# A change to a kernel

A Trainium2 kernel in raw Bass. Each change is traced through the code before it is run; then its result is given, and at the end why.

## The inputs

From the reference program:

~~~python
kernel_name = 'mk_decoder_preln_d1_seqx_r4_39f440'
~~~

The reference program's inputs, by name, type and shape:

~~~text
x: float32 [16, 128, 256]
ctx_1024: float32 [16, 128, 256]
L0_attn_W_qkv: float32 [256, 768]
L0_attn_W_proj: float32 [256, 256]
L0_attn_b_proj: float32 [256]
L0_attn_lambda_q1: float32 [8]
L0_attn_lambda_k1: float32 [8]
L0_attn_lambda_q2: float32 [8]
L0_attn_lambda_k2: float32 [8]
L0_attn_subln_w: float32 [16]
L0_xattn_Wq: float32 [256, 256]
L0_xattn_bq: float32 [256]
L0_xattn_Wk: float32 [256, 256]
L0_xattn_bk: float32 [256]
L0_xattn_Wv: float32 [256, 256]
L0_xattn_bv: float32 [256]
L0_xattn_Wf: float32 [256, 256]
L0_xattn_bf: float32 [256]
L0_ffn_router_w: float32 [256, 16]
L0_ffn_expert_bias: float32 [16]
L0_ffn_shared_w1: float32 [1, 256, 1024]
L0_ffn_shared_w2: float32 [1, 256, 1024]
L0_ffn_shared_w3: float32 [1, 1024, 256]
L0_ffn_routed_w1: float32 [16, 256, 256]
L0_ffn_routed_w2: float32 [16, 256, 256]
L0_ffn_routed_w3: float32 [16, 256, 256]
~~~

## The kernel

This version passes the check below. Parts that the changes do not touch are left out, as marked.

~~~python
from contextlib import ExitStack
import numpy as np
import concourse.bass as bass
from concourse import mybir
ALU = mybir.AluOpType
ACT = mybir.ActivationFunctionType
F32 = mybir.dt.float32
BF16 = mybir.dt.bfloat16
I32 = mybir.dt.int32
U32 = mybir.dt.uint32
AX_X = mybir.AxisListType.X
ds = bass.ds
P = 128
NB, D = 16, 256
T = NB * P
KT = D // P
H, HD = 16, 8
VD = 2 * HD
VP = 32
LAMBDA_INIT = 0.8 - 0.6 * float(np.exp(-0.3 * 12))
EPS = 1e-5
FLT_MAX = float(np.finfo(np.float32).max)
SQ_MAX = (FLT_MAX / VD) ** 0.5 * (1 - 2.0 ** -20)
SUM_MAX = FLT_MAX / VD ** 2
TEMPERATURE = 8.0
NE, RH, SH = 16, 256, 1024
NT = 2 * T // P + NE
ZT, EL = 4, 4
CB = 4
NC = NB // CB
CT = CB * P
PAIRS = [(0, 0), (1, 1), (0, 2), (0, 1), (1, 0), (2, 0)]
Q_RUNS = [(0, 0, 2), (2, 0, 1), (3, 0, 3)]
K_RUNS = [(0, 0, 3), (3, 1, 1), (4, 0, 1), (5, 0, 1)]
FETCHES = len(Q_RUNS) + len(K_RUNS) + 1
HU = H // 2
MU = 2 * HU
UNITS, LEAD = 4, 3
STEPS = 2 * NB
KQ = len(PAIRS) * HD
KM = KQ + 3
FS = SH // P
class Own:
    def __init__(self, eng, sem):
        self.eng, self.sem, self.n = eng, sem, 0
    def mark(self, ins):
        ins.then_inc(self.sem, 1)
        self.n += 1
    def settle(self):
        self.eng.wait_ge(self.sem, self.n)
def decoder_layer(nc, x, ctx_1024, W_qkv, W_proj, b_proj, lq1, lk1, lq2, lk2, subln_w,
# ... lines 52 to 54 left out
    with es:
        def sb(name, shape, dt=F32, stack=es):
            return stack.enter_context(nc.sbuf_tensor(name, shape, dt))
        def sem(name):
            return es.enter_context(nc.semaphore(name))
        ps = es.enter_context(nc.psum_tensor("ps", [P, 8, 512], F32))
        X = sb("X", [P, NB, D])
        ident = sb("ident", [P, P])
# ... lines 63 to 65 left out
        minus_half = sb("minus_half", [P, 64])
        bq_c = sb("bq_c", [P, KT])
        bk_c = sb("bk_c", [P, KT])
        sub_c = sb("sub_c", [P, 1])
        lam = sb("lam", [P, 4, HD])
        lw = sb("lw", [P, 8])
        neg_lam = sb("neg_lam", [P, 1])
# ... lines 73 to 86 left out
        norm = Norm("", sb, 0)
        xT = norm.xT
        p2 = ExitStack()
        Wp = sb("Wp", [P, 2, D], F32, p2)
        WT = {n: sb("WT" + n, [P, KT, D], F32, p2) for n in ("q", "k", "v", "f")}
        Cx = sb("Cx", [P, NB, D], F32, p2)
        bp_b = sb("bp_b", [P, D], F32, p2)
        bv_b = sb("bv_b", [P, D], F32, p2)
        bf_b = sb("bf_b", [P, D], F32, p2)
        zero = sb("zero", [P, D], F32, p2)
        fits = sb("fits", [P, CB * 16], F32, p2)
# ... lines 98 to 104 left out
        Wraw = sb("Wraw", [P, 4, KT, D], F32, p1)
        s2 = ExitStack()
        Qp, Kp = ([sb(f"pack_{n}{u}", [P, MU, 2 * P], BF16, s2) for u in range(UNITS)] for n in "qk")
# ... lines 108 to 113 left out
        OT = sb("OT", [P, 2, 512], F32, s2)
# ... lines 115 to 124 left out
        def wt(name, shape):
            return wts.enter_context(nc.sbuf_tensor(name, shape, F32, side="right"))
# ... lines 127 to 129 left out
        XN = wt("XN", [P, NB, D])
# ... lines 131 to 134 left out
        s3 = ExitStack()
        On = sb("On", [P, CB * 16, VD], F32, s3)
        oT = sb("oT", [P, CB, 2, P], F32, s3)
        xc = sb("xc", [P, CB, D], F32, s3)
        cT = sb("cT", [P, KT, CT], F32, s3)
        qT = sb("qT", [P, KT, CT], F32, s3)
        kT = sb("kT", [P, KT, CT], F32, s3)
        vp = sb("vp", [P, CB, D], F32, s3)
        nm = sb("nm", [P, CB], F32, s3)
        den = sb("den", [P, CB], F32, s3)
        pr_ = sb("pr_", [P, CB, P], F32, s3)
        pT = sb("pT", [P, CB, P], F32, s3)
        coT = sb("coT", [P, CB, KT * P], F32, s3)
        fo = xc
        s3.close()
        p2.close()
# ... lines 151 to 165 left out
        both = sb("both", [P, NB, NE], F32, sr)
        before = sb("before", [P, NB + 1, NE], F32, sr)
        back = sb("back", [P, NE], F32, sr)
        ones = sb("ones", [P, P], F32, sr)
        earlier = sb("earlier", [P, P], F32, sr)
# ... lines 171 to 188 left out
        V = Own(nc.vector, sem("vector_order"))
        G = Own(nc.gpsimd, sem("gpsimd_order"))
        x_in = [sem(f"x_in{c}") for c in range(NC)]
        W_in, later_in, ctx_in = sem("W_qkv_in"), sem("later_in"), sem("ctx_in")
# ... lines 193 to 201 left out
        m_put = [sem(f"max_put{q}") for q in range(4)]
        s_done, exped, valued, pv_done, o_turned, inverted, weighed, combined = (
            sem(n) for n in ("s_done", "exped", "valued", "pv_done", "o_turned", "inverted", "weighed", "combined"))
        wt_turned, wt_put, lam_summed, lam_exped, lam_made, wp_made = (
            sem(n) for n in ("wt_turned", "wt_put", "lam_summed", "lam_exped", "lam_made", "wp_made"))
        o_clipped, o_squared, o_summed, o_eps, o_scaled, bp_added, o_normed = (
            sem(n) for n in ("o_clipped", "o_squared", "o_summed", "o_eps", "o_scaled", "bp_added", "o_normed"))
        ctx_copied, ctx_turned, cT_put, keys_made, kT_put, vals_made, vp_put, o_made = (
            sem(n) for n in ("ctx_copied", "ctx_turned", "cT_put", "keys_made", "kT_put", "vals_made", "vp_put", "o_made"))
        x_added, ctx_added, q_made, qT_put, s_made, nm_made, p_exped, p_normed, p_turned, pT_put = (
            sem(n) for n in ("x_added", "ctx_added", "q_made", "qT_put", "s_made", "nm_made", "p_exped", "p_normed",
                             "p_turned", "pT_put"))
        co_made, coT_put, f_made, fo_put, gelued, x_done = (
            sem(n) for n in ("co_made", "coT_put", "f_made", "fo_put", "gelued", "x_done"))
        zeroed, xT_stored, XN_put = sem("x_slots_zeroed"), sem("xT_stored"), sem("XN_put")
        logits_made, logits_put, sigmoided = sem("logits_made"), sem("logits_put"), sem("sigmoided")
        xT_in = [sem(f"xT_in{c}") for c in range(NC)]
# ... lines 219 to 231 left out
        LATER_WEIGHTS, LATER = 16 * (n_later - UNITS), 16 * n_later
        CLEARED_V, CLEARED_G = 6, 5
        def rows(t, c):
            return t[:, c * CB:(c + 1) * CB, :]
        def attn_of(c):
            return Ob[:, c * CB:(c + 1) * CB, :, :, :, :].rearrange("p b a k i d -> p (b a k i) d")
        def wide2(v):
            return v[:, :].unsqueeze(1).to_broadcast([P, 2, D])
        def wide(v):
            return v[:, :].unsqueeze(1).to_broadcast([P, NB, NE])
        def per_token(v):
            return v.unsqueeze(2).to_broadcast([P, NB, NE])
        def flat(v):
            return v[:, :, :].rearrange("p j e -> p (j e)")
        def tensor_program():
            t = nc.tensor
            def turn(N, n):
                for j in range(CB):
                    t.wait_ge(N.normed, CB * n + j + 1)
                    if n and j == 0:
                        t.wait_ge(N.put, 2 * n)
                    for k in range(KT):
                        lo = (j % 2 * KT + k) * P
                        r = t.transpose(ps[:, N.bank + j // 2, lo:lo + P], N.xn[:, j, k * P:(k + 1) * P], ident[:, :])
                    if j % 2:
                        r.then_inc(N.turned, 1)
            def qkv(c):
                t.wait_ge(norm.put, 2 * (c + 1))
                for f in range(4):
                    if c:
                        t.wait_ge(rests, 4 * (c - 1) + f + 1)
                    for k in range(KT):
                        r = t.matmul(ps[:, 2 + f, :], Wqk[:, k, f, :, :].rearrange("p d m -> p (d m)"), xT[:, k, :],
                                     start=(k == 0), stop=(k == KT - 1))
                    r.then_inc(qk_made, 1)
                for j in range(CB):
                    if c or j >= 2:
                        t.wait_ge(vt_put, CB * c + j - 1)
                    for k in range(KT):
                        r = t.matmul(ps[:, 6 + j % 2, 0:D], xT[:, k, j * P:(j + 1) * P], Wqkv[:, k, 2 * D:3 * D],
                                     start=(k == 0), stop=(k == KT - 1))
                    r.then_inc(v_made, 1)
            def scores(s, g):
                u, lo, n = s // 2 % UNITS, (s % 2) * P, 4 * s + g
                if g == 0:
                    t.wait_ge(packed[u], 16 * FETCHES * (s // 2 // UNITS + 1))
                if n >= 2:
                    t.wait_ge(maxed, n - 1)
                for m in range(4):
                    r = t.matmul(ps[:, g % 2, m * P:(m + 1) * P], Qp[u][0:KM, 4 * g + m, lo:lo + P],
                                 Kp[u][0:KM, 4 * g + m, lo:lo + P], start=True, stop=True)
                r.then_inc(scored, 1)
            def turn_max(s):
                t.wait_ge(parted, s + 1)
                if s:
                    t.wait_ge(m_copied, s)
                t.transpose(ps[:, 7, 0:P // 2].bitcast(BF16), mpart[:, s % 4, :], identb[:, :]).then_inc(m_turned, 1)
            def exps(s, g):
# ... lines 290 to 294 left out
                for hh in range(2):
                    for m in range(2):
                        k = m * HU + 2 * g + hh
                        r = t.matmul(ps[:, 2 + g % 2, (2 * hh + m) * P:(2 * hh + m + 1) * P],
                                     Kp[u][0:KM, k, lo:lo + P], Qp[u][0:KM, k, lo:lo + P], start=True, stop=True)
                r.then_inc(s_done, 1)
            def pv(s, a):
                t.wait_ge(exped, 4 * s + 2 * a + 2)
                t.wait_ge(valued, s + 1)
                if s >= 2:
                    t.wait_ge(o_turned, s - 1)
                for h in range(4):
                    r = t.matmul(ps[VP * h:VP * (h + 1), 5 + s % 2, a * 2 * P:(a + 1) * 2 * P],
                                 Vs[:, s % 4, 4 * a + h, :],
                                 prob[:, (s % 2) * 4 + 2 * a + h // 2, h % 2 * 2 * P:(h % 2 + 1) * 2 * P],
                                 start=True, stop=True, tile_position=(0, VP * h))
                r.then_inc(pv_done, 1)
            def turn_weights():
                t.wait_ge(later_in, LATER)
                for i in range(4):
                    if i == 3:
                        t.wait_ge(wt_put, 3)
                    for e in range(KT):
                        for k in range(KT):
                            r = t.transpose(ps[:, 4 + i % 3, k * D + e * P:k * D + (e + 1) * P],
                                            Wraw[:, i, e, k * P:(k + 1) * P], ident[:, :])
                    r.then_inc(wt_turned, 1)
                t.wait_ge(wt_put, 4)
            def turn_context(c):
                t.wait_ge(ctx_copied, c + 1)
                for j in range(CB):
                    for k in range(KT):
                        lo = (j % 2 * KT + k) * P
                        r = t.transpose(ps[:, 6 + j // 2, lo:lo + P], xc[:, j, k * P:(k + 1) * P], ident[:, :])
                    if j % 2:
                        r.then_inc(ctx_turned, 1)
            def project_keys(c):
                t.wait_ge(cT_put, 2 * (c + 1))
                for e in range(KT):
                    for k in range(KT):
                        r = t.matmul(ps[:, 2 + e, :], WT["k"][:, k, e * P:(e + 1) * P], cT[:, k, :],
                                     start=(k == 0), stop=(k == KT - 1))
                    r.then_inc(keys_made, 1)
            def project_queries(c):
                t.wait_ge(norm.put, 2 * (NC + c + 1))
                if c:
                    t.wait_ge(fo_put, 2 * c)
                for e in range(KT):
                    for k in range(KT):
                        r = t.matmul(ps[:, 4 + e, :], WT["q"][:, k, e * P:(e + 1) * P], xT[:, k, :],
                                     start=(k == 0), stop=(k == KT - 1))
                    r.then_inc(q_made, 1)
            def project_values(c):
                t.wait_ge(kT_put, 2 * (c + 1))
                for j in range(CB):
                    for k in range(KT):
                        r = t.matmul(ps[:, 2 + j // 2, j % 2 * D:(j % 2 + 1) * D], cT[:, k, j * P:(j + 1) * P],
                                     WT["v"][:, k, :], start=(k == 0), stop=(k == KT - 1))
                    if j % 2:
                        r.then_inc(vals_made, 1)
            def project_o(c):
                t.wait_ge(vp_put, 2 * (c + 1))
                t.wait_ge(o_normed, c + 1)
                for j in range(CB):
                    for a in range(2):
                        r = t.matmul(ps[:, 2 + j // 2, j % 2 * D:(j % 2 + 1) * D], oT[:, j, a, :], Wp[:, a, :],
                                     start=(a == 0), stop=(a == 1))
                    if j % 2:
                        r.then_inc(o_made, 1)
            def route_logits(c, bank):
                t.wait_ge(norm3.put, 2 * (c + 1))
                for j in range(CB):
                    for k in range(KT):
                        r = t.matmul(ps[:, bank, j * NE:(j + 1) * NE], norm3.xT[:, k, j * P:(j + 1) * P], Wr[:, k, :],
                                     start=(k == 0), stop=(k == KT - 1))
                r.then_inc(logits_made, 1)
            def cross(c):
                more, route = c < NC - 1, c > 0
                if more:
                    turn_context(c + 1)
                    t.wait_ge(x_added, 2 * (c + 1))
                    project_keys(c + 1)
                if c:
                    t.wait_ge(p_exped, c)
                turn(norm, NC + c)
                project_queries(c)
                if route:
                    turn(norm3, c - 1)
                t.wait_ge(qT_put, 2 * (c + 1))
                t.wait_ge(kT_put, 2 * (c + 1))
                for j in range(CB):
                    for k in range(KT):
                        r = t.matmul(ps[:, 0, j * P:(j + 1) * P], qT[:, k, j * P:(j + 1) * P],
                                     kT[:, k, j * P:(j + 1) * P], start=(k == 0), stop=(k == KT - 1))
                r.then_inc(s_made, 1)
                if route:
                    route_logits(c - 1, 1)
                if more:
                    project_values(c + 1)
                for j in range(CB):
                    t.wait_ge(p_normed, CB * c + j + 1)
                    r = t.transpose(ps[:, 4, j * P:(j + 1) * P], pr_[:, j, :], ident[:, :])
                r.then_inc(p_turned, 1)
                t.wait_ge(pT_put, c + 1)
                t.wait_ge(vp_put, 2 * (c + 1))
                for j in range(CB):
                    for e in range(KT):
                        lo = (j % 2 * KT + e) * P
                        r = t.matmul(ps[:, 6 + j // 2, lo:lo + P], vp[:, j, e * P:(e + 1) * P], pT[:, j, :],
                                     start=True, stop=True)
                    if j % 2:
                        r.then_inc(co_made, 1)
                t.wait_ge(coT_put, 2 * (c + 1))
                for j in range(CB):
                    for k in range(KT):
                        r = t.matmul(ps[:, 4 + j // 2, j % 2 * D:(j % 2 + 1) * D], coT[:, j, k * P:(k + 1) * P],
                                     WT["f"][:, k, :], start=(k == 0), stop=(k == KT - 1))
                    if j % 2:
                        r.then_inc(f_made, 1)
                if more:
                    project_o(c + 1)
            def shared_up(c, f):
                n = FS * c + f
                if f == 0:
                    t.wait_ge(xT_in[c], 16)
                if n >= 2:
                    t.wait_ge(gated, n - 1)
                for w, bank in ((W1s, 2 * (f % 2)), (W2s, 2 * (f % 2) + 1)):
                    for k in range(KT):
                        r = t.matmul(ps[:, bank, :], w[:, k, f * P:(f + 1) * P], xTs[c % 2][:, k, :],
                                     start=(k == 0), stop=(k == KT - 1))
                r.then_inc(up_made, 1)
# ... lines 427 to 486 left out
            for j in range(LEAD):
                for g in range(4):
                    scores(j, g)
                if j == 0:
                    turn_weights()
                if j >= 1:
                    t.wait_ge(identb_made, 1)
                    turn_max(j - 1)
# ... lines 495 to 514 left out
            for c in range(NC):
                cross(c)
            t.wait_ge(shared_in, 48)
            t.wait_ge(fo_put, 2 * NC)
            t.wait_ge(p_exped, NC)
            shared_up(0, 0)
            shared_up(0, 1)
            t.wait_ge(coT_put, 2 * NC)
            turn(norm3, NC - 1)
            shared_up(0, 2)
            route_logits(NC - 1, 5)
# ... lines 526 to 560 left out
        def vector_program():
# ... lines 562 to 593 left out
            def split(c):
                if c < NC - 1:
                    v.wait_ge(x_in[c + 1], 16)
                    stats(norm, c + 1, c + 1)
                for f in range(4):
                    n = 4 * c + f
                    v.wait_ge(firsts, n + 1)
                    if n >= 2:
                        v.wait_ge(thirds, n - 1)
                    v.tensor_tensor(rest[:, f % 2, :], ps[:, 2 + f, :], part[:, 0, f, :], ALU.subtract).then_inc(rests, 1)
                    v.wait_ge(rests, n + 1)
                    if c and f == 0:
                        v.wait_ge(parts_stored, 96 * c)
                    v.tensor_copy(part[:, 1, f, :], rest[:, f % 2, :]).then_inc(seconds, 1)
                    if c < NC - 1 and f == 1:
                        normalize(norm, c + 1, c + 1)
            def max_of(s, g):
                n = 4 * s + g
                if g == 0 and s >= 4:
                    v.wait_ge(parted, s - 3)
                v.wait_ge(scored, n + 1)
                v.tensor_reduce(nmax[:, s % 4, 4 * g:4 * g + 4], ps[:, g % 2, :].rearrange("p (m t) -> p m t", m=4),
                                AX_X, ALU.max, negate=True).then_inc(maxed, 1)
# ... lines 617 to 625 left out
            def prepare_weights():
                v.wait_ge(later_in, LATER)
                for i in range(2):
                    r = v.tensor_tensor(lam[:, 2 * i, :], lam[:, 2 * i, :], lam[:, 2 * i + 1, :], ALU.mult)
                V.mark(r)
                V.settle()
                for i in range(2):
                    r = v.tensor_reduce(lw[:, i:i + 1], lam[:, 2 * i, :], AX_X, ALU.add)
                r.then_inc(lam_summed, 1)
                v.wait_ge(lam_exped, 1)
                V.mark(v.tensor_tensor(lw[:, 4:5], lw[:, 3:4], lw[:, 2:3], ALU.subtract))
                V.settle()
                v.tensor_scalar(neg_lam[:, :], lw[:, 4:5], -LAMBDA_INIT, None, ALU.add).then_inc(lam_made, 1)
                v.tensor_scalar(Wp[:, :, :], Wp[:, :, :], sub_c[:, 0:1], 1.0 - LAMBDA_INIT,
                                ALU.mult, ALU.mult).then_inc(wp_made, 1)
            def clip_o(c):
                v.wait_ge(combined, 2 * CB * (c + 1))
                V.mark(v.tensor_scalar(sq[:, :, :], attn_of(c), 1.0 / VD, SQ_MAX, ALU.mult, ALU.min))
                V.settle()
                v.tensor_scalar(sq[:, :, :], sq[:, :, :], -SQ_MAX, None, ALU.max).then_inc(o_clipped, 1)
# ... lines 646 to 656 left out
            def norm_o(c):
                if c:
                    v.wait_ge(o_scaled, c)
                V.mark(v.tensor_tensor(yo_[:, :], yo_[:, :], fits[:, :], ALU.mult))
                V.settle()
                V.mark(v.tensor_tensor(On[:, :, :], attn_of(c), yo_[:, :].unsqueeze(2).to_broadcast([P, 64, VD]), ALU.mult))
                V.settle()
                v.transpose(oT[:, :, :, :].rearrange("p b a t -> p (b a t)"),
                            On[:, :, :].rearrange("p b d -> p (b d)")).then_inc(o_normed, 1)
            def put_values(c):
                for i in range(2):
                    v.wait_ge(vals_made, 2 * c + i + 1)
                    v.tensor_tensor(vp[:, 2 * i:2 * i + 2, :], ps[:, 2 + i, :].rearrange("p (j d) -> p j d", j=2),
                                    wide2(bv_b), ALU.add).then_inc(vp_put, 1)
            def cross(c):
                more, route = c < NC - 1, c > 0
                for i in range(2):
                    v.wait_ge(o_made, 2 * c + i + 1)
                    v.wait_ge(bp_added, c + 1)
                    xi = X[:, c * CB + 2 * i:c * CB + 2 * i + 2, :]
                    v.tensor_tensor(xi, ps[:, 2 + i, :].rearrange("p (j d) -> p j d", j=2), xi, ALU.add).then_inc(x_added, 1)
                v.wait_ge(x_added, 2 * (c + 1))
                stats(norm, NC + c, c)
                normalize(norm, NC + c, c)
                if route:
                    v.wait_ge(x_done, 2 * c)
                    stats(norm3, c - 1, c - 1)
                if more:
                    clip_o(c + 1)
                if route:
                    if c >= 2:
                        v.wait_ge(XN_put, 16 * (c - 1))
                    normalize(norm3, c - 1, c - 1)
                if more:
                    sum_o(c + 1)
                v.wait_ge(s_made, c + 1)
                V.mark(v.tensor_reduce(nm[:, :], ps[:, 0, :].rearrange("p (j t) -> p j t", j=CB), AX_X, ALU.max, negate=True))
                V.settle()
                v.tensor_scalar(nm[:, :], nm[:, :], 1.0 / TEMPERATURE, None, ALU.mult).then_inc(nm_made, 1)
                if route:
                    v.wait_ge(logits_made, c)
                    v.tensor_copy(score[:, (c - 1) * CB:c * CB, :].rearrange("p j e -> p (j e)"),
                                  ps[:, 1, 0:CB * NE]).then_inc(logits_put, 1)
                v.wait_ge(p_exped, c + 1)
                V.mark(v.reciprocal(den[:, :], den[:, :]))
                V.settle()
                for j in range(CB):
                    v.tensor_scalar(pr_[:, j, :], pr_[:, j, :], den[:, j:j + 1], None, ALU.mult).then_inc(p_normed, 1)
                if more:
                    v.wait_ge(co_made, 2 * (c + 1))
                    put_values(c + 1)
                    norm_o(c + 1)
                for i in range(2):
                    v.wait_ge(f_made, 2 * c + i + 1)
                    v.tensor_tensor(fo[:, 2 * i:2 * i + 2, :], ps[:, 4 + i, :].rearrange("p (j d) -> p j d", j=2),
                                    wide2(bf_b), ALU.add).then_inc(fo_put, 1)
                v.wait_ge(ctx_added, c + 1)
                for i in range(2):
                    v.wait_ge(gelued, 2 * c + i + 1)
                    xi = X[:, c * CB + 2 * i:c * CB + 2 * i + 2, :]
                    v.tensor_tensor(xi, xi, fo[:, 2 * i:2 * i + 2, :], ALU.add).then_inc(x_done, 1)
# ... lines 718 to 795 left out
            def add_routed(c, j):
                b = c * CB + j
                v.scalar_tensor_tensor(X[:, b, :], back_to[0][:, b, :], gate[:, 0, b:b + 1], X[:, b, :],
                                       ALU.mult, ALU.add).then_inc(routed_added, 1)
                v.wait_ge(routed_added, 2 * b + 1)
                v.scalar_tensor_tensor(X[:, b, :], back_to[1][:, b, :], gate[:, 1, b:b + 1], X[:, b, :],
                                       ALU.mult, ALU.add).then_inc(routed_added, 1)
# ... lines 803 to 823 left out
                split(c)
            for j in range(LEAD):
                if j == 1:
                    prepare_weights()
                for g in range(4):
                    max_of(j, g)
            for s in range(STEPS):
# ... lines 831 to 890 left out
                add_routed(3, j)
        def scalar_program():
            a = nc.scalar
            def put_turned(N, n):
                for i in range(2):
                    a.wait_ge(N.turned, 2 * n + i + 1)
                    a.activation(N.xT[:, :, 2 * i * P:2 * (i + 1) * P].rearrange("p k (j t) -> p k j t", j=2),
                                 ps[:, N.bank + i, :].rearrange("p (j k t) -> p k j t", j=2, k=KT),
                                 ACT.Copy).then_inc(N.put, 1)
            def qkv(c):
                for f in range(4):
                    a.wait_ge(qk_made, 4 * c + f + 1)
                    if c and f == 0:
                        a.wait_ge(parts_stored, 96 * c)
                    a.activation(part[:, 0, f, :], ps[:, 2 + f, :], ACT.Copy).then_inc(firsts, 1)
                for j in range(CB):
                    a.wait_ge(v_made, CB * c + j + 1)
                    a.activation(Vt[:, c * CB + j, :, :].rearrange("p h d -> p (h d)"), ps[:, 6 + j % 2, 0:D],
                                 ACT.Copy).then_inc(vt_put, 1)
            def copy_max(s):
                a.wait_ge(m_turned, s + 1)
                if s >= 4:
                    a.wait_ge(m_put[s % 4], 16 * (s // 4))
                a.activation(mT[:, s % 4, :], ps[:, 7, 0:P // 2].bitcast(BF16), ACT.Copy).then_inc(m_copied, 1)
# ... lines 915 to 919 left out
            def square_o(c):
                a.wait_ge(o_clipped, c + 1)
                a.activation(sq[:, :, :], sq[:, :, :], ACT.Square).then_inc(o_squared, 1)
            def put_context(c):
                if c >= 2:
                    a.wait_ge(x_done, 2 * (c - 1))
                a.activation(xc[:, :, :], rows(Cx, c), ACT.Copy).then_inc(ctx_copied, 1)
                for i in range(2):
                    a.wait_ge(ctx_turned, 2 * c + i + 1)
                    a.activation(cT[:, :, 2 * i * P:2 * (i + 1) * P].rearrange("p k (j t) -> p k j t", j=2),
                                 ps[:, 6 + i, :].rearrange("p (j k t) -> p k j t", j=2, k=KT), ACT.Copy).then_inc(cT_put, 1)
            def put_keys(c):
                for e in range(KT):
                    a.wait_ge(keys_made, KT * c + e + 1)
                    a.activation(kT[:, e, :], ps[:, 2 + e, :], ACT.Identity, bias=bk_c[:, e:e + 1]).then_inc(kT_put, 1)
            def cross(c):
                more, route = c < NC - 1, c > 0
                if more:
                    put_context(c + 1)
                put_turned(norm, NC + c)
                if more:
                    square_o(c + 1)
                for e in range(KT):
                    a.wait_ge(q_made, KT * c + e + 1)
                    a.activation(qT[:, e, :], ps[:, 4 + e, :], ACT.Identity, bias=bq_c[:, e:e + 1]).then_inc(qT_put, 1)
                if route:
                    if c >= 2:
                        a.wait_ge(xT_stored, 16 * (c - 1))
                    put_turned(norm3, c - 1)
                a.wait_ge(s_made, c + 1)
                if more:
                    put_keys(c + 1)
                a.wait_ge(nm_made, c + 1)
                for j in range(CB):
                    r = a.activation(pr_[:, j, :], ps[:, 0, j * P:(j + 1) * P], ACT.Exp, scale=1.0 / TEMPERATURE,
                                     bias=nm[:, j:j + 1], accum_out=den[:, j:j + 1])
                r.then_inc(p_exped, 1)
                a.wait_ge(p_turned, c + 1)
                a.activation(pT[:, :, :].rearrange("p b t -> p (b t)"), ps[:, 4, :], ACT.Copy).then_inc(pT_put, 1)
                for i in range(2):
                    a.wait_ge(co_made, 2 * c + i + 1)
                    a.activation(coT[:, 2 * i:2 * i + 2, :].rearrange("p j t -> p (j t)"), ps[:, 6 + i, :],
                                 ACT.Copy).then_inc(coT_put, 1)
                a.wait_ge(fo_put, 2 * (c + 1))
                for i in range(2):
                    a.activation(fo[:, 2 * i:2 * i + 2, :], fo[:, 2 * i:2 * i + 2, :], ACT.Gelu).then_inc(gelued, 1)
            def shared_silu(c, f):
                n = FS * c + f
                a.wait_ge(up_made, n + 1)
                if n >= 2:
                    a.wait_ge(gated, n - 1)
                a.activation(sil[:, f % 2, :], ps[:, 2 * (f % 2), :], ACT.Silu).then_inc(silued, 1)
# ... lines 972 to 995 left out
                qkv(c)
                if c < NC - 1:
                    put_turned(norm, c + 1)
            for i, n in enumerate(("q", "k", "v", "f")):
                a.wait_ge(wt_turned, i + 1)
                a.activation(WT[n][:, :, :], ps[:, 4 + i % 3, :].rearrange("p (k e) -> p k e", k=KT), ACT.Copy).then_inc(wt_put, 1)
            a.wait_ge(lam_summed, 1)
            a.activation(lw[:, 2:4], lw[:, 0:2], ACT.Exp).then_inc(lam_exped, 1)
            copy_max(0)
            copy_max(1)
# ... lines 1006 to 1061 left out
            def split(c):
                if c < NC - 1:
                    scale(norm, c + 1)
                for f in range(4):
                    g.wait_ge(seconds, 4 * c + f + 1)
                    if c and f == 0:
                        g.wait_ge(parts_stored, 96 * c)
                    g.tensor_tensor(part[:, 2, f, :], rest[:, f % 2, :], part[:, 1, f, :], ALU.subtract).then_inc(thirds, 1)
# ... lines 1070 to 1108 left out
            def cross(c):
                scale(norm, NC + c)
                if c:
                    scale(norm3, c - 1)
                g.wait_ge(norm.normed, CB * (NC + c + 1))
                g.tensor_tensor(rows(X, c), rows(X, c), rows(Cx, c), ALU.add).then_inc(ctx_added, 1)
                if c < NC - 1:
                    scale_o(c + 1)
                    add_bias(c + 1)
# ... lines 1118 to 1179 left out
        def sync_program():
# ... lines 1181 to 1184 left out
            def later(dst, src):
                q.dma_start(dst, src).then_inc(later_in, 16)
            def row(w, n):
                return w.rearrange("(o n) -> o n", o=1).to_broadcast([P, n])
# ... lines 1189 to 1205 left out
            def fetch_k(unit):
                fetch(unit, Kp[unit % UNITS], 2 + unit % 2, K_RUNS)
# ... lines 1208 to 1211 left out
            def route_store(c):
                q.wait_ge(norm3.put, 2 * (c + 1))
                q.dma_start(xT_all[c], norm3.xT[:, :, :]).then_inc(xT_stored, 16)
                q.dma_start(rows(XN, c), norm3.xn[:, :, :]).then_inc(XN_put, 16)
            def fetch_xT(c):
                if c >= 2:
                    q.wait_ge(up_made, FS * (c - 1))
                q.wait_ge(xT_stored, 16 * (c + 1))
                q.dma_start(xTs[c % 2][:, :, :], xT_all[c]).then_inc(xT_in[c], 16)
# ... lines 1221 to 1232 left out
            with nc.allow_non_contiguous_dma(reason="short vectors, once"):
                later(bq_c[:, :], bq.rearrange("(t p) -> p t", p=P))
                later(bk_c[:, :], bk.rearrange("(t p) -> p t", p=P))
            for dst, src in ((bp_b, b_proj), (bv_b, bv), (bf_b, bf)):
                later(dst[:, :], row(src, D))
            for i, w in enumerate((lq1, lk1, lq2, lk2)):
                later(lam[:, i, :], row(w, HD))
# ... lines 1240 to 1280 left out
            for n in range(0, NT, ZT):
                q.dma_start(x_slots[n * P:(n + ZT) * P, :].rearrange("(n p) d -> p n d", p=P),
                            zero[:, :].unsqueeze(1).to_broadcast([P, ZT, D])).then_inc(zeroed, 16)
            for c in range(NC - 1):
                route_store(c)
            q.wait_ge(qT_put, 2 * NC)
            q.wait_ge(norm.turned, 2 * 2 * NC)
            fetch_xT(0)
            fetch_xT(1)
# ... lines 1290 to 1314 left out
_INS = ['x', 'ctx_1024', 'L0_attn_W_qkv', 'L0_attn_W_proj', 'L0_attn_b_proj', 'L0_attn_lambda_q1',
# ... lines 1316 to 1319 left out
def scratch(nc):
    return [nc.dram_tensor("qk_parts", (NB // 2, 4, 3, HD, MU, 2 * P), BF16, kind="Internal").ap(),
            nc.dram_tensor("xT_all", (NC, P, KT, CT), F32, kind="Internal").ap(),
            nc.dram_tensor("x_slots", (NT * P, D), F32, kind="Internal").ap(),
            nc.dram_tensor("y_slots", (NT * P, D), F32, kind="Internal").ap()]
def kernel(**inputs):
# ... lines 1326 to 1329 left out
    for name in _INS:
        a = np.ascontiguousarray(inputs[name])
        arrays[f"in_{name}_dram"] = a
        args.append(nc.dram_tensor(f"in_{name}_dram", a.shape, F32, kind="ExternalInput").ap())
    args.append(nc.dram_tensor("out_0_dram", (NB, P, D), F32, kind="ExternalOutput").ap())
# ... lines 1335 to 1339 left out
~~~

## The check

Each version is built for the chip and then run in the instruction-level simulator with its race detector on. The run must end, and the outputs must be finite and agree with the reference within bounds. A version can fail by a data race, a semaphore race, a deadlock, NaN or inf, wrong values, a read of memory that it has not written, or a refusal by the build. The simulator fills memory that was never written with NaN and refuses most reads of bytes that still belong to an earlier tile.

## Change 1, to the kernel above

~~~diff
--- before.py
+++ after.py
@@ -66,6 +66,7 @@
         minus_half = sb("minus_half", [P, 64])
         bq_c = sb("bq_c", [P, KT])
         bk_c = sb("bk_c", [P, KT])
+        bv_c = sb("bv_c", [P, KT])
         sub_c = sb("sub_c", [P, 1])
         lam = sb("lam", [P, 4, HD])
         lw = sb("lw", [P, 8])
@@ -88,10 +89,12 @@
         xT = norm.xT
         p2 = ExitStack()
         Wp = sb("Wp", [P, 2, D], F32, p2)
-        WT = {n: sb("WT" + n, [P, KT, D], F32, p2) for n in ("q", "k", "v", "f")}
+        WfT, A_T, M_T = (sb(n, [P, KT, D], F32, p2) for n in ("WfT", "A_T", "M_T"))
+        kb_c = sb("kb_c", [P, KT], F32, p2)
+        lift = sb("lift", [P, KT], F32, p2)
+        bv_x = sb("bv_x", [P, KT, P], F32, p2)
         Cx = sb("Cx", [P, NB, D], F32, p2)
         bp_b = sb("bp_b", [P, D], F32, p2)
-        bv_b = sb("bv_b", [P, D], F32, p2)
         bf_b = sb("bf_b", [P, D], F32, p2)
         zero = sb("zero", [P, D], F32, p2)
         fits = sb("fits", [P, CB * 16], F32, p2)
@@ -137,14 +140,12 @@
         oT = sb("oT", [P, CB, 2, P], F32, s3)
         xc = sb("xc", [P, CB, D], F32, s3)
         cT = sb("cT", [P, KT, CT], F32, s3)
-        qT = sb("qT", [P, KT, CT], F32, s3)
         kT = sb("kT", [P, KT, CT], F32, s3)
         vp = sb("vp", [P, CB, D], F32, s3)
         nm = sb("nm", [P, CB], F32, s3)
         den = sb("den", [P, CB], F32, s3)
         pr_ = sb("pr_", [P, CB, P], F32, s3)
         pT = sb("pT", [P, CB, P], F32, s3)
-        coT = sb("coT", [P, CB, KT * P], F32, s3)
         fo = xc
         s3.close()
         p2.close()
@@ -202,17 +203,17 @@
         m_put = [sem(f"max_put{q}") for q in range(4)]
         s_done, exped, valued, pv_done, o_turned, inverted, weighed, combined = (
             sem(n) for n in ("s_done", "exped", "valued", "pv_done", "o_turned", "inverted", "weighed", "combined"))
-        wt_turned, wt_put, lam_summed, lam_exped, lam_made, wp_made = (
-            sem(n) for n in ("wt_turned", "wt_put", "lam_summed", "lam_exped", "lam_made", "wp_made"))
+        lifted, wf_turned, wf_put, a_made, a_put, b_made, b_put, m_made, m_put_ = (
+            sem(n) for n in ("lifted", "wf_turned", "wf_put", "a_made", "a_put", "b_made", "b_put", "m_made", "m_put"))
+        lam_summed, lam_exped, lam_made, wp_made = (
+            sem(n) for n in ("lam_summed", "lam_exped", "lam_made", "wp_made"))
         o_clipped, o_squared, o_summed, o_eps, o_scaled, bp_added, o_normed = (
             sem(n) for n in ("o_clipped", "o_squared", "o_summed", "o_eps", "o_scaled", "bp_added", "o_normed"))
         ctx_copied, ctx_turned, cT_put, keys_made, kT_put, vals_made, vp_put, o_made = (
             sem(n) for n in ("ctx_copied", "ctx_turned", "cT_put", "keys_made", "kT_put", "vals_made", "vp_put", "o_made"))
-        x_added, ctx_added, q_made, qT_put, s_made, nm_made, p_exped, p_normed, p_turned, pT_put = (
-            sem(n) for n in ("x_added", "ctx_added", "q_made", "qT_put", "s_made", "nm_made", "p_exped", "p_normed",
-                             "p_turned", "pT_put"))
-        co_made, coT_put, f_made, fo_put, gelued, x_done = (
-            sem(n) for n in ("co_made", "coT_put", "f_made", "fo_put", "gelued", "x_done"))
+        x_added, ctx_added, s_made, nm_made, p_exped, p_turned, pT_put = (
+            sem(n) for n in ("x_added", "ctx_added", "s_made", "nm_made", "p_exped", "p_turned", "pT_put"))
+        f_made, fo_put, gelued, x_done = (sem(n) for n in ("f_made", "fo_put", "gelued", "x_done"))
         zeroed, xT_stored, XN_put = sem("x_slots_zeroed"), sem("xT_stored"), sem("XN_put")
         logits_made, logits_put, sigmoided = sem("logits_made"), sem("logits_put"), sem("sigmoided")
         xT_in = [sem(f"xT_in{c}") for c in range(NC)]
@@ -235,8 +236,6 @@
             return t[:, c * CB:(c + 1) * CB, :]
         def attn_of(c):
             return Ob[:, c * CB:(c + 1) * CB, :, :, :, :].rearrange("p b a k i d -> p (b a k i) d")
-        def wide2(v):
-            return v[:, :].unsqueeze(1).to_broadcast([P, 2, D])
         def wide(v):
             return v[:, :].unsqueeze(1).to_broadcast([P, NB, NE])
         def per_token(v):
@@ -278,8 +277,8 @@
                 if n >= 2:
                     t.wait_ge(maxed, n - 1)
                 for m in range(4):
-                    r = t.matmul(ps[:, g % 2, m * P:(m + 1) * P], Qp[u][0:KM, 4 * g + m, lo:lo + P],
-                                 Kp[u][0:KM, 4 * g + m, lo:lo + P], start=True, stop=True)
+                    r = t.matmul(ps[:, g % 2, m * P:(m + 1) * P], Qp[u][:, 4 * g + m, lo:lo + P],
+                                 Kp[u][:, 4 * g + m, lo:lo + P], start=True, stop=True)
                 r.then_inc(scored, 1)
             def turn_max(s):
                 t.wait_ge(parted, s + 1)
@@ -296,7 +295,7 @@
                     for m in range(2):
                         k = m * HU + 2 * g + hh
                         r = t.matmul(ps[:, 2 + g % 2, (2 * hh + m) * P:(2 * hh + m + 1) * P],
-                                     Kp[u][0:KM, k, lo:lo + P], Qp[u][0:KM, k, lo:lo + P], start=True, stop=True)
+                                     Kp[u][:, k, lo:lo + P], Qp[u][:, k, lo:lo + P], start=True, stop=True)
                 r.then_inc(s_done, 1)
             def pv(s, a):
                 t.wait_ge(exped, 4 * s + 2 * a + 2)
@@ -309,17 +308,35 @@
                                  prob[:, (s % 2) * 4 + 2 * a + h // 2, h % 2 * 2 * P:(h % 2 + 1) * 2 * P],
                                  start=True, stop=True, tile_position=(0, VP * h))
                 r.then_inc(pv_done, 1)
-            def turn_weights():
+            def multiply_weights():
                 t.wait_ge(later_in, LATER)
-                for i in range(4):
-                    if i == 3:
-                        t.wait_ge(wt_put, 3)
+                for e in range(KT):
+                    for k in range(KT):
+                        r = t.transpose(ps[:, 4, k * D + e * P:k * D + (e + 1) * P],
+                                        Wraw[:, 3, e, k * P:(k + 1) * P], ident[:, :])
+                r.then_inc(wf_turned, 1)
+                t.wait_ge(lifted, 1)
+                for k in range(KT):
                     for e in range(KT):
-                        for k in range(KT):
-                            r = t.transpose(ps[:, 4 + i % 3, k * D + e * P:k * D + (e + 1) * P],
-                                            Wraw[:, i, e, k * P:(k + 1) * P], ident[:, :])
-                    r.then_inc(wt_turned, 1)
-                t.wait_ge(wt_put, 4)
+                        r = t.matmul(ps[:, 5, k * D:(k + 1) * D], Wraw[:, 1, e, k * P:(k + 1) * P], Wraw[:, 0, e, :],
+                                     start=(e == 0), stop=(e == KT - 1))
+                r.then_inc(a_made, 1)
+                for e in range(KT):
+                    for k in range(KT):
+                        r = t.matmul(ps[:, 6, e:e + 1], Wraw[:, 0, k, e * P:(e + 1) * P], bk_c[:, k:k + 1],
+                                     start=(k == 0), stop=(k == KT - 1))
+                t.wait_ge(wf_put, 1)
+                for e in range(KT):
+                    r = t.matmul(ps[:, 6, D:2 * D], bv_x[:, e, :], WfT[:, e, :], start=(e == 0), stop=(e == KT - 1))
+                r.then_inc(b_made, 1)
+                for k in range(KT):
+                    for e in range(KT):
+                        r = t.matmul(ps[:, 4, k * D:(k + 1) * D], Wraw[:, 2, e, k * P:(k + 1) * P], WfT[:, e, :],
+                                     start=(e == 0), stop=(e == KT - 1))
+                r.then_inc(m_made, 1)
+                t.wait_ge(a_put, 1)
+                t.wait_ge(b_put, 2)
+                t.wait_ge(m_put_, 1)
             def turn_context(c):
                 t.wait_ge(ctx_copied, c + 1)
                 for j in range(CB):
@@ -332,24 +349,15 @@
                 t.wait_ge(cT_put, 2 * (c + 1))
                 for e in range(KT):
                     for k in range(KT):
-                        r = t.matmul(ps[:, 2 + e, :], WT["k"][:, k, e * P:(e + 1) * P], cT[:, k, :],
+                        r = t.matmul(ps[:, 2 + e, :], A_T[:, k, e * P:(e + 1) * P], cT[:, k, :],
                                      start=(k == 0), stop=(k == KT - 1))
                     r.then_inc(keys_made, 1)
-            def project_queries(c):
-                t.wait_ge(norm.put, 2 * (NC + c + 1))
-                if c:
-                    t.wait_ge(fo_put, 2 * c)
-                for e in range(KT):
-                    for k in range(KT):
-                        r = t.matmul(ps[:, 4 + e, :], WT["q"][:, k, e * P:(e + 1) * P], xT[:, k, :],
-                                     start=(k == 0), stop=(k == KT - 1))
-                    r.then_inc(q_made, 1)
             def project_values(c):
                 t.wait_ge(kT_put, 2 * (c + 1))
                 for j in range(CB):
                     for k in range(KT):
                         r = t.matmul(ps[:, 2 + j // 2, j % 2 * D:(j % 2 + 1) * D], cT[:, k, j * P:(j + 1) * P],
-                                     WT["v"][:, k, :], start=(k == 0), stop=(k == KT - 1))
+                                     M_T[:, k, :], start=(k == 0), stop=(k == KT - 1))
                     if j % 2:
                         r.then_inc(vals_made, 1)
             def project_o(c):
@@ -377,38 +385,30 @@
                 if c:
                     t.wait_ge(p_exped, c)
                 turn(norm, NC + c)
-                project_queries(c)
                 if route:
                     turn(norm3, c - 1)
-                t.wait_ge(qT_put, 2 * (c + 1))
+                t.wait_ge(norm.put, 2 * (NC + c + 1))
                 t.wait_ge(kT_put, 2 * (c + 1))
                 for j in range(CB):
                     for k in range(KT):
-                        r = t.matmul(ps[:, 0, j * P:(j + 1) * P], qT[:, k, j * P:(j + 1) * P],
+                        r = t.matmul(ps[:, 0, j * P:(j + 1) * P], xT[:, k, j * P:(j + 1) * P],
                                      kT[:, k, j * P:(j + 1) * P], start=(k == 0), stop=(k == KT - 1))
                 r.then_inc(s_made, 1)
                 if route:
                     route_logits(c - 1, 1)
                 if more:
                     project_values(c + 1)
-                for j in range(CB):
-                    t.wait_ge(p_normed, CB * c + j + 1)
+                t.wait_ge(p_exped, c + 1)
+                if c:
+                    t.wait_ge(fo_put, CB * c)
+                for j in range(CB):
                     r = t.transpose(ps[:, 4, j * P:(j + 1) * P], pr_[:, j, :], ident[:, :])
                 r.then_inc(p_turned, 1)
                 t.wait_ge(pT_put, c + 1)
                 t.wait_ge(vp_put, 2 * (c + 1))
                 for j in range(CB):
-                    for e in range(KT):
-                        lo = (j % 2 * KT + e) * P
-                        r = t.matmul(ps[:, 6 + j // 2, lo:lo + P], vp[:, j, e * P:(e + 1) * P], pT[:, j, :],
-                                     start=True, stop=True)
-                    if j % 2:
-                        r.then_inc(co_made, 1)
-                t.wait_ge(coT_put, 2 * (c + 1))
-                for j in range(CB):
-                    for k in range(KT):
-                        r = t.matmul(ps[:, 4 + j // 2, j % 2 * D:(j % 2 + 1) * D], coT[:, j, k * P:(k + 1) * P],
-                                     WT["f"][:, k, :], start=(k == 0), stop=(k == KT - 1))
+                    r = t.matmul(ps[:, 4 + j // 2, j % 2 * D:(j % 2 + 1) * D], pT[:, j, :], vp[:, j, :],
+                                 start=True, stop=True)
                     if j % 2:
                         r.then_inc(f_made, 1)
                 if more:
@@ -487,8 +487,8 @@
             for j in range(LEAD):
                 for g in range(4):
                     scores(j, g)
-                if j == 0:
-                    turn_weights()
+                if j == 1:
+                    multiply_weights()
                 if j >= 1:
                     t.wait_ge(identb_made, 1)
                     turn_max(j - 1)
@@ -515,11 +515,10 @@
             for c in range(NC):
                 cross(c)
             t.wait_ge(shared_in, 48)
-            t.wait_ge(fo_put, 2 * NC)
+            t.wait_ge(fo_put, CB * NC)
             t.wait_ge(p_exped, NC)
             shared_up(0, 0)
             shared_up(0, 1)
-            t.wait_ge(coT_put, 2 * NC)
             turn(norm3, NC - 1)
             shared_up(0, 2)
             route_logits(NC - 1, 5)
@@ -638,6 +637,22 @@
                 v.tensor_scalar(neg_lam[:, :], lw[:, 4:5], -LAMBDA_INIT, None, ALU.add).then_inc(lam_made, 1)
                 v.tensor_scalar(Wp[:, :, :], Wp[:, :, :], sub_c[:, 0:1], 1.0 - LAMBDA_INIT,
                                 ALU.mult, ALU.mult).then_inc(wp_made, 1)
+            def lift_queries():
+                v.wait_ge(later_in, LATER)
+                V.mark(v.tensor_reduce(lift[:, :], Wraw[:, 0, :, :], AX_X, ALU.add))
+                V.settle()
+                V.mark(v.tensor_tensor(lift[:, :], bq_c[:, :], lift[:, :], ALU.subtract))
+                V.settle()
+                V.mark(v.tensor_scalar(lift[:, :], lift[:, :], 1.0 / D, None, ALU.mult))
+                V.settle()
+                v.tensor_copy(bv_x[:, :, :], bv_c[:, :].unsqueeze(2).to_broadcast([P, KT, P]))
+                for e in range(KT):
+                    r = v.tensor_scalar(Wraw[:, 0, e, :], Wraw[:, 0, e, :], lift[:, e:e + 1], None, ALU.add)
+                r.then_inc(lifted, 1)
+            def put_biases():
+                v.wait_ge(b_made, 1)
+                v.tensor_copy(kb_c[:, :], ps[:, 6, 0:KT]).then_inc(b_put, 1)
+                v.tensor_tensor(bf_b[:, :], ps[:, 6, D:2 * D], bf_b[:, :], ALU.add).then_inc(b_put, 1)
             def clip_o(c):
                 v.wait_ge(combined, 2 * CB * (c + 1))
                 V.mark(v.tensor_scalar(sq[:, :, :], attn_of(c), 1.0 / VD, SQ_MAX, ALU.mult, ALU.min))
@@ -666,8 +681,8 @@
             def put_values(c):
                 for i in range(2):
                     v.wait_ge(vals_made, 2 * c + i + 1)
-                    v.tensor_tensor(vp[:, 2 * i:2 * i + 2, :], ps[:, 2 + i, :].rearrange("p (j d) -> p j d", j=2),
-                                    wide2(bv_b), ALU.add).then_inc(vp_put, 1)
+                    v.tensor_copy(vp[:, 2 * i:2 * i + 2, :],
+                                  ps[:, 2 + i, :].rearrange("p (j d) -> p j d", j=2)).then_inc(vp_put, 1)
             def cross(c):
                 more, route = c < NC - 1, c > 0
                 for i in range(2):
@@ -701,15 +716,12 @@
                 V.mark(v.reciprocal(den[:, :], den[:, :]))
                 V.settle()
                 for j in range(CB):
-                    v.tensor_scalar(pr_[:, j, :], pr_[:, j, :], den[:, j:j + 1], None, ALU.mult).then_inc(p_normed, 1)
+                    v.wait_ge(f_made, 2 * c + j // 2 + 1)
+                    v.scalar_tensor_tensor(fo[:, j, :], ps[:, 4 + j // 2, j % 2 * D:(j % 2 + 1) * D], den[:, j:j + 1],
+                                           bf_b[:, :], ALU.mult, ALU.add).then_inc(fo_put, 1)
                 if more:
-                    v.wait_ge(co_made, 2 * (c + 1))
                     put_values(c + 1)
                     norm_o(c + 1)
-                for i in range(2):
-                    v.wait_ge(f_made, 2 * c + i + 1)
-                    v.tensor_tensor(fo[:, 2 * i:2 * i + 2, :], ps[:, 4 + i, :].rearrange("p (j d) -> p j d", j=2),
-                                    wide2(bf_b), ALU.add).then_inc(fo_put, 1)
                 v.wait_ge(ctx_added, c + 1)
                 for i in range(2):
                     v.wait_ge(gelued, 2 * c + i + 1)
@@ -824,6 +836,9 @@
                 split(c)
             for j in range(LEAD):
                 if j == 1:
+                    lift_queries()
+                if j == 2:
+                    put_biases()
                     prepare_weights()
                 for g in range(4):
                     max_of(j, g)
@@ -891,12 +906,12 @@
                 add_routed(3, j)
         def scalar_program():
             a = nc.scalar
-            def put_turned(N, n):
+            def put_turned(N, n, plus=0.0):
                 for i in range(2):
                     a.wait_ge(N.turned, 2 * n + i + 1)
                     a.activation(N.xT[:, :, 2 * i * P:2 * (i + 1) * P].rearrange("p k (j t) -> p k j t", j=2),
                                  ps[:, N.bank + i, :].rearrange("p (j k t) -> p k j t", j=2, k=KT),
-                                 ACT.Copy).then_inc(N.put, 1)
+                                 ACT.Copy, bias=plus).then_inc(N.put, 1)
             def qkv(c):
                 for f in range(4):
                     a.wait_ge(qk_made, 4 * c + f + 1)
@@ -931,17 +946,14 @@
             def put_keys(c):
                 for e in range(KT):
                     a.wait_ge(keys_made, KT * c + e + 1)
-                    a.activation(kT[:, e, :], ps[:, 2 + e, :], ACT.Identity, bias=bk_c[:, e:e + 1]).then_inc(kT_put, 1)
+                    a.activation(kT[:, e, :], ps[:, 2 + e, :], ACT.Identity, bias=kb_c[:, e:e + 1]).then_inc(kT_put, 1)
             def cross(c):
                 more, route = c < NC - 1, c > 0
                 if more:
                     put_context(c + 1)
-                put_turned(norm, NC + c)
+                put_turned(norm, NC + c, 1.0)
                 if more:
                     square_o(c + 1)
-                for e in range(KT):
-                    a.wait_ge(q_made, KT * c + e + 1)
-                    a.activation(qT[:, e, :], ps[:, 4 + e, :], ACT.Identity, bias=bq_c[:, e:e + 1]).then_inc(qT_put, 1)
                 if route:
                     if c >= 2:
                         a.wait_ge(xT_stored, 16 * (c - 1))
@@ -956,11 +968,7 @@
                 r.then_inc(p_exped, 1)
                 a.wait_ge(p_turned, c + 1)
                 a.activation(pT[:, :, :].rearrange("p b t -> p (b t)"), ps[:, 4, :], ACT.Copy).then_inc(pT_put, 1)
-                for i in range(2):
-                    a.wait_ge(co_made, 2 * c + i + 1)
-                    a.activation(coT[:, 2 * i:2 * i + 2, :].rearrange("p j t -> p (j t)"), ps[:, 6 + i, :],
-                                 ACT.Copy).then_inc(coT_put, 1)
-                a.wait_ge(fo_put, 2 * (c + 1))
+                a.wait_ge(fo_put, CB * (c + 1))
                 for i in range(2):
                     a.activation(fo[:, 2 * i:2 * i + 2, :], fo[:, 2 * i:2 * i + 2, :], ACT.Gelu).then_inc(gelued, 1)
             def shared_silu(c, f):
@@ -996,9 +1004,9 @@
                 qkv(c)
                 if c < NC - 1:
                     put_turned(norm, c + 1)
-            for i, n in enumerate(("q", "k", "v", "f")):
-                a.wait_ge(wt_turned, i + 1)
-                a.activation(WT[n][:, :, :], ps[:, 4 + i % 3, :].rearrange("p (k e) -> p k e", k=KT), ACT.Copy).then_inc(wt_put, 1)
+            for tile, bank, made, put in ((WfT, 4, wf_turned, wf_put), (A_T, 5, a_made, a_put), (M_T, 4, m_made, m_put_)):
+                a.wait_ge(made, 1)
+                a.activation(tile[:, :, :], ps[:, bank, :].rearrange("p (k e) -> p k e", k=KT), ACT.Copy).then_inc(put, 1)
             a.wait_ge(lam_summed, 1)
             a.activation(lw[:, 2:4], lw[:, 0:2], ACT.Exp).then_inc(lam_exped, 1)
             copy_max(0)
@@ -1233,7 +1241,8 @@
             with nc.allow_non_contiguous_dma(reason="short vectors, once"):
                 later(bq_c[:, :], bq.rearrange("(t p) -> p t", p=P))
                 later(bk_c[:, :], bk.rearrange("(t p) -> p t", p=P))
-            for dst, src in ((bp_b, b_proj), (bv_b, bv), (bf_b, bf)):
+                later(bv_c[:, :], bv.rearrange("(t p) -> p t", p=P))
+            for dst, src in ((bp_b, b_proj), (bf_b, bf)):
                 later(dst[:, :], row(src, D))
             for i, w in enumerate((lq1, lk1, lq2, lk2)):
                 later(lam[:, i, :], row(w, HD))
@@ -1283,7 +1292,7 @@
                             zero[:, :].unsqueeze(1).to_broadcast([P, ZT, D])).then_inc(zeroed, 16)
             for c in range(NC - 1):
                 route_store(c)
-            q.wait_ge(qT_put, 2 * NC)
+            q.wait_ge(s_made, NC)
             q.wait_ge(norm.turned, 2 * 2 * NC)
             fetch_xT(0)
             fetch_xT(1)
~~~

### Trace

1. The hunks, in order.
- Tiles: `bv_c` added. `WT` (4 tiles) becomes `WfT, A_T, M_T`, with `kb_c`, `lift`, `bv_x` added. `bv_b`, `qT`, `coT` go.
- Semaphores: `wt_*`, `q_made`, `qT_put`, `p_normed`, `co_made`, `coT_put` go. `lifted`, `wf_*`, `a_*`, `b_*`, `m_made`, `m_put_` come. `wide2` goes.
- `scores`, `exps`: `[0:KM]` becomes `[:]` on `Qp`, `Kp`.
- `multiply_weights` replaces `turn_weights`: banks 4, 5, 6, moved from j=0 to j=1.
- `project_keys` uses `A_T`, `project_values` uses `M_T`, `project_queries` goes.
- Tensor `cross`: scores from `xT`, transposes of unnormalised `pr_`, one product into banks 4 and 5. Two tail waits change.
- Vector: `lift_queries`, `put_biases`, plain copy in `put_values`, `fo` by `scalar_tensor_tensor`.
- Scalar: `plus` in `put_turned`, bias `kb_c`, three weight copies, no `qT` or `coT`.
- Sync: `bv_c` loaded in place of `bv_b`; `qT_put` wait becomes `s_made`.

2. Algebra of the lift. `lift = (bq - rowsum)/D` is added to each row of Wq, and `put_turned(norm, NC + c, 1.0)` stores x+1. The product is Wq·x + rowsum + lift·(sum x + 256), which is Wq·x + bq if sum x is 0. That rests on `normalize` and `scale`, which are left out; a mean-subtracting norm without gain satisfies it. The Trainium skill's ACTIVATE is func(scale·in + bias), and 1.0 is an immediate. The first-stage calls and `norm3` keep 0.0.

3. Matrix orientation. Wraw has output row e·128+p on partition p. `A_T` block k has stationary `Wraw[:,1,e,k]` and moving `Wraw[:,0,e,:]`, giving sum over m of Wk[m,c]Wq'[m,x], with c on partitions. `project_keys` takes column block e, giving x on partitions, so `xT` against `kT` contracts x. `kb_c` column e is Wq'ᵀbk. `M_T` is sum over v of Wv[v,c]·WfT[v,o]. `bv_x` has bv repeated over 128 columns, so bank 6 columns 256..511 hold Wf·bv on every partition. All indices match.

4. PSUM groups in `multiply_weights`. Bank 6 takes two single-column groups and then a 256-column one. A `start` clears the whole bank's bits, as the Trainium skill's PSUM page says, but data stays, and each group is finished before the next starts. Bank 4 gets Wf transposes, then after `t.wait_ge(wf_put, 1)` the M product. Bank 5 is read by scalar while tensor is in 6 and 4. No collision appears among the new accesses.

5. Does the setup cycle? Vector at j=0 runs max_of(0), at j=1 `lift_queries` and max_of(1), at j=2 `put_biases`. Tensor needs maxed 3..6 for scores(1), which come before `put_biases`. Then it needs `lifted` (vector, earlier), `wf_put` (scalar), and `b_put` 2 from vector, which has scored=8 by then. Scalar copies wf, A, M in the order of tensor's increments, then waits `lam_summed`, which vector makes after `put_biases`. There is no cycle in the printed lines.

6. New vector operands. Each link in `lift` has a mark and settle. `lifted` rides on the last add; the `bv_x` copy is earlier on that strict-FIFO queue, the same completion reliance as `r.then_inc(lam_summed, 1)`. `bk_c`, `bv_c`, `bq_c` are loaded by `later`, covered by `LATER`; one call added and one removed leaves the count unchanged. `bf_b` is rewritten, then read chunks later: tensor waits `b_put` 2 before anything leading to `f_made`, so that read is ordered.

7. `cross`, c=0, 2, 3. Scores into bank 0 wait `norm.put` 10, 14, 16, so scalar has emptied bank 0 and filled `xT`. `pr_` transposes wait p_exped 1, 3, 4 and, with c, `fo_put` 8 and 12 at c=2 and 3; four increments per chunk agree. Bank 4 is then emptied by `pT_put` before the product overwrites it. `fo` j=0..3 waits f_made 2c+1, 2c+1, 2c+2, 2c+2. It has one PSUM input, legal on VectorE.

8. What the removed waits guarded. `co_made` protected `vp`; now `put_values(c+1)` follows f_made 2c+2, after all `vp` reads. `den` is read by vector until fo_put 4(c+1), for which scalar waits before the next chunk's exps. Between chunks, `xT` is rewritten only after the next `norm.turned`, behind the score matmuls in PE order. Context data in `xc` is turned before `fo` lands there. Banks 6 and 7 no longer hold the cross product, so the tail `coT_put` wait has nothing left to protect.

9. Cross deadlock at c=1. PE: s_made 2, route_logits, project_values(2) on kT_put 6, p_exped 2. Scalar: s_made 2, put_keys(2), nm_made 2, exps. Vector: nm_made, logits, p_exped, then f_made. Each wait is met by something earlier.

10. Later overlays. Were `xTs` placed over the start of `p2`, `fetch_xT(0)` and `(1)` would write 8 KiB; Wp, WfT, A_T, M_T make exactly 8 KiB, all read before s_made reaches 4. The s3 tiles move by about 2 KiB, those behind the removed `qT` by about 6 KiB; the later allocations are left out, so those overlaps stay open. Space shrinks overall.

11. Full-height packs. KM = 48+3 = 51, so rows 51..127 of `Qp` and `Kp` are now contracted. Are they written? Printed K and Q runs cover 6·8 = 48 rows, and the three others come from max and constant rows. No added line clears rows 51..127. `CLEARED_V, CLEARED_G = 6, 5` counts eleven clears, compatible with eight pack tiles plus three others, but the clearing lines and `fetch` are left out. A clear of whole tiles gives zero products; an absent or 64-row clear would make the first scores read memory that has not been written. This is undecided by the printed code, leaning to whole-tile clears, since a fence counts them and the change adds none.

12. Weighing. The weight folding, waits, banks and engine orders close. Open are pack rows 51..127 (a read of memory not written, if not cleared) and the shifted overlays. The riskiest closed access is `vp` being overwritten, closed by `v.wait_ge(f_made, 2 * c + j // 2 + 1)`. The forecast is a pass, with a read of unwritten memory in the packs as the main alternative.

Verdict before the run: it passes the check (chance of passing: 69 in 100).

### Result

The version passed the check. It also gave the right result on a Trainium2 chip.

## Why change 1 passed

A near version failed with a data race:

~~~text
PsumBankConflict: PSUM bank conflict (core 0): DVE READ(ps) and the earlier PE WRITE(ps) both use PSUM bank 4, partitions 0-31, and nothing orders them: the earlier instruction is PE instruction #1496 and engine DVE is only synchronized with PE instructions through #1495.
Prior Instruction I-2196 :  PE Matmult out=[dt.float32@ps_set+2304:[[4096, 128], [1, 256]]] in=[dt.float32@vp_set+256:[[1024, 128], [1, 256]], dt.float32@pT_set+128:[[512, 128], [1, 128]]] start_tensor_calc=True stop_tensor_calc=True tile_size=(128, 128) tile_position=(0, 0)  update:S[f_made]++1
[cut]
~~~

From that version to this one:

~~~diff
--- before.py
+++ after.py
@@ -408,6 +408,8 @@
                 t.wait_ge(vp_put, 2 * (c + 1))
                 for j in range(CB):
-                    t.matmul(ps[:, 4 + j // 2, j % 2 * D:(j % 2 + 1) * D], pT[:, j, :], vp[:, j, :],
-                             start=True, stop=True).then_inc(f_made, 1)
+                    r = t.matmul(ps[:, 4 + j // 2, j % 2 * D:(j % 2 + 1) * D], pT[:, j, :], vp[:, j, :],
+                                 start=True, stop=True)
+                    if j % 2:
+                        r.then_inc(f_made, 1)
                 if more:
                     project_o(c + 1)
@@ -715,5 +717,5 @@
                 V.settle()
                 for j in range(CB):
-                    v.wait_ge(f_made, CB * c + j + 1)
+                    v.wait_ge(f_made, 2 * c + j // 2 + 1)
                     v.scalar_tensor_tensor(fo[:, j, :], ps[:, 4 + j // 2, j % 2 * D:(j % 2 + 1) * D], den[:, j:j + 1],
                                            bf_b[:, :], ALU.mult, ALU.add).then_inc(fo_put, 1)
~~~

The easiest place to break is bank 4. The products for `j` 0 and 1 both land there: `ps[:, 4 + j // 2, j % 2 * D:(j % 2 + 1) * D]`. VectorE reads the first half as soon as its wait opens. In this version `r.then_inc(f_made, 1)` stands under `if j % 2:`, and `v.wait_ge(f_made, 2 * c + j // 2 + 1)` asks for 2c+1 at `j` 0 and 1, and for 2c+2 at `j` 2 and 3. A bank is therefore read only after both of its products have completed.

The near version incremented after every matmul and waited for `CB * c + j + 1`. At `j` 0 that let VectorE in while the matmul for `j` 1 could still write. The message fits: the output offset 2304 is 4·512+256, and the operands `vp`+256 and `pT`+128 are those of `j` 1. VectorE was synchronised only through #1495, likely the `j` 0 matmul, and not #1496. The reading instruction is not printed; it is likely the `fo` operation.

The rule comes from the message and from the Trainium skill's PSUM page: two engines must be ordered per bank and quadrant, even when their columns are disjoint. Reuse of bank 4 by the next chunk's transposes is held by `t.wait_ge(fo_put, CB * c)`.

The trace in hindsight. The forecast was right. Step 7 decided it, with its waits of 2c+1, 2c+1, 2c+2, 2c+2. It listed the counts without asking what an earlier opening at `j` 0 would do to bank 4. Step 12 quoted the right line but credited it with guarding `vp`, which it also does through step 8, so the bank conflict went unnamed. Steps 2, 10 and 11 rested partly on left-out lines: the zero mean of the norm, the later overlays, and the clearing of pack rows 51 to 127. The pass settles these for the checked run: no read of unwritten memory came from the packs and the outputs agreed. The chip's right result agrees.

To carry over. When VectorE begins reading parts of a PSUM bank that TensorE fills with several matmuls, check that its wait counts the last matmul into that bank, not only the one that wrote the columns being read.
